# A change to a kernel

A Trainium2 kernel in Tile. Each change is traced through the code before it is run; then its result is given, and at the end why.

## The inputs

From the reference program:

~~~python
kernel_name = 'mk_flamingo_gated_d4_seqx_r8_5b54b5'
~~~

The reference program's inputs, by name, type and shape:

~~~text
x: float32 [32, 128, 128]
ctx_2048: float32 [32, 128, 256]
itok_Bx1_68_817: int32 [32, 1]
mask_BxS2_ik0: int32 [32, 128]
mask_BxS2_if0: int32 [32, 128]
g_xattn: float32 [4]
g_ffn: float32 [4]
L0_xattn_b: float32 [128]
L0_ffn_w1_w: float32 [512, 128]
L0_ffn_w1_s: float32 [512]
L0_ffn_w2_w: float32 [512, 128]
L0_ffn_w2_s: float32 [512]
L0_ffn_h1_w: float32 [512, 512]
L0_ffn_h1_s: float32 [512]
L0_ffn_h2_w: float32 [512, 512]
L0_ffn_h2_s: float32 [512]
L0_ffn_w3_w: float32 [128, 512]
L0_ffn_w3_s: float32 [128]
L1_xattn_w_qkv: float32 [384, 128]
L1_xattn_w_proj: float32 [128, 128]
L1_xattn_b_proj: float32 [128]
L1_ffn_g1: float32 [128]
L1_ffn_g2: float32 [128]
L1_ffn_w_down: float32 [128, 64]
L1_ffn_wq: float32 [64, 64]
L1_ffn_wk: float32 [64, 64]
L1_ffn_wv: float32 [64, 64]
L1_ffn_w_up: float32 [64, 128]
L1_ffn_router_w: float32 [128, 8]
L1_ffn_w1: float32 [8, 128, 256]
L1_ffn_w2: float32 [8, 256, 128]
L1_ffn_w3: float32 [8, 128, 256]
L2_xattn_b: float32 [1]
L2_ffn_gamma: float32 [128]
L2_ffn_beta: float32 [128]
L2_ffn_Wg: float32 [8, 128]
L2_ffn_bg: float32 [8]
L2_ffn_W1: float32 [8, 512, 128]
L2_ffn_b1: float32 [8, 512]
L2_ffn_W2: float32 [8, 128, 512]
L2_ffn_b2: float32 [8, 128]
L3_xattn_W_in: float32 [128, 128]
L3_xattn_b_in: float32 [128]
L3_xattn_g_res: float32 [128]
L3_xattn_g_init: float32 [256]
L3_ffn_w_gate: float32 [512, 128]
L3_ffn_w_up: float32 [512, 128]
L3_ffn_w_down: float32 [128, 512]
~~~

## The kernel

This version passes the check below. Parts that the changes do not touch are left out, as marked.

~~~python
import math
from contextlib import ExitStack
from itertools import chain
import ml_dtypes
import numpy as np
import concourse.bass as bass
import concourse.tile as tile
from concourse import mybir
from concourse._compat import with_exitstack
F32 = mybir.dt.float32
F32R = mybir.dt.float32r
BF = mybir.dt.bfloat16
I32 = mybir.dt.int32
AF = mybir.ActivationFunctionType
ALU = mybir.AluOpType
AX = mybir.AxisListType
PSUM = bass.MemoryType.PSUM
# ... lines 18 to 25 stand in the diff
        self.at, self.n = {}, 0
        for name, w in widths.items():
            self.at[name] = (self.n, w)
            self.n += w
    def __call__(self, t, name, parts=slice(None)):
        a, w = self.at[name]
# ... lines 32 to 50 stand in the diff
    ctx: ExitStack,
    tc: tile.TileContext,
    x: bass.AP,
    ctx_kT: bass.AP,
    ctx_all: bass.AP,
    seq_len: bass.AP,
    mask: bass.AP,
    patch_lens: bass.AP,
    cst_d: bass.AP,
    cbf_d: bass.AP,
    col_d: bass.AP,
# ... lines 62 to 72 stand in the diff
    B = x.shape[0]
    NG = B // NB
    cp = ctx.enter_context(tc.tile_pool(name="const", bufs=1))
    row = cp.tile([P, ROW.n], F32, name="row")
    nc.sync.dma_start(out=row, in_=row_d.partition_broadcast(P))
    seq_i = cp.tile([P, B], I32, name="seq_i")
    nc.sync.dma_start(out=seq_i, in_=seq_len.partition_broadcast(P))
    cst = cp.tile([P, CST.n], F32, name="cst")
    nc.sync.dma_start(out=cst, in_=cst_d)
    col = cp.tile([P, COL.n], F32, name="col")
    nc.sync.dma_start(out=col, in_=col_d)
    cbf = cp.tile([P, CBF.n], BF, name="cbf")
    nc.sync.dma_start(out=cbf, in_=cbf_d)
    dram = ctx.enter_context(tc.tile_pool(name="stacks", bufs=1, space=DRAM))
    xs = []
# ... lines 88 to 92 left out
    def load_weights(stack, cols, src, names, label):
        wp = stack.enter_context(tc.tile_pool(name=label, bufs=1))
        t = wp.tile([P, cols.n], F32, name=label)
        for name in names:
            nc.sync.dma_start(out=cols(t, name), in_=cols(src, name))
        return t
# ... lines 99 to 106 left out
    ident = CST(cst, "ident")
    ones = CST(cst, "ones")
    ident_b = CBF(cbf, "ident")
    ones_b = CBF(cbf, "ones")
    iota_p = CST(cst, "iota_p")
# ... lines 112 to 114 left out
    gates = cp.tile([P, 8], F32, name="gates")
# ... lines 116 to 126 left out
    def split3(hi, mid, lo, src, scratch):
        nc.vector.tensor_copy(hi, src)
        nc.vector.tensor_tensor(scratch, src, hi, ALU.subtract)
        nc.vector.tensor_copy(mid, scratch)
        nc.vector.tensor_tensor(lo, scratch, mid, ALU.subtract)
    bias_rows = {}
    with tc.tile_pool(name="prep", bufs=1) as pp, tc.tile_pool(name="prep_ps", bufs=2, space=PSUM) as ppp:
        for name, bias in (("bias0", bias0), ("bias2", bias2)):
            parts = pp.tile([P, 3, B], BF, tag=f"parts_{name}", name=f"parts_{name}")
            rest = pp.tile([P, B], F32, tag="rest", name=f"rest_{name}")
            split3(parts[:, 0], parts[:, 1], parts[:, 2], bias, rest)
            tp = ppp.tile([3 * B, P], BF, tag="tp", name=f"tp_{name}")
# ... lines 139 to 144 left out
    def rpow(pool, ss, n, eps=EPS):
# ... lines 146 to 149 left out
    def bc(a, n=D):
        return a[:, :, None].to_broadcast([a.shape[0], a.shape[1], n])
# ... lines 152 to 157 left out
    def layernorm(pool, a, tag="y", bufs=None, halves=False):
        s = pool.tile([P, NB], F32, tag="st", name="s")
        nc.vector.tensor_reduce(s, a, AX.X, ALU.add)
        nc.vector.tensor_scalar(s, s, -1.0 / D, None, ALU.mult)
        xc = pool.tile([P, NB, D], F32, tag="scr", name="xc")
        nc.vector.tensor_tensor(xc, a, bc(s), ALU.add)
        r = rms_scale(pool, xc)
        y = pool.tile([P, NB, D], F32, tag=tag, name="y", bufs=bufs)
        if halves:
            for e in range(2):
                nc.vector.tensor_tensor(
                    y[:, :, 64 * e : 64 * (e + 1)].rearrange("p b (h d) -> p b h d", d=8),
                    xc.rearrange("p b (h e d) -> p e b h d", e=2, d=8)[:, e],
                    r[:, :, None, None].to_broadcast([P, NB, 8, 8]), ALU.mult,
                )
        else:
            nc.vector.tensor_tensor(y, xc, bc(r), ALU.mult)
        return y
    def transposed(psum, a, n=D, bufs=None):
        tp = psum.tile([P, NB, P], F32, tag="tp", name="tp", bufs=bufs)
        for b in range(NB):
            nc.tensor.transpose(tp[:n, b, :], a[:, b, :], ident)
        return tp[:n]
    def flat(a):
        return a.rearrange("p b s -> p (b s)")
    def add_gated(xg, i, res):
        nc.vector.scalar_tensor_tensor(flat(xg), flat(res), gates[:, i : i + 1], flat(xg), ALU.mult, ALU.add)
# ... lines 185 to 194 left out
        rest = pool.tile([P, NB * P], F32, tag="rest", name="rest", bufs=1)[:n]
# ... lines 196 to 216 left out
        def __init__(self, pool, psum, avs, H, d, n_keys, bias=None):
            self.pool, self.psum, self.avs, self.bias = pool, psum, avs, bias
            self.H, self.halves = H, max(1, d // 8)
            self.d = d // self.halves
            self.blocks = 4 * self.halves
            self.slots, self.ahead = {}, {}
            for n in ["q"] + [f"k{i}" for i in range(n_keys)]:
                tiles = []
                for i in range(self.N):
                    t = pool.tile([P, self.blocks, NB, P], BF, name=f"stack_{n}{i}", bufs=1)
                    eng = nc.vector if i % 2 == 0 else nc.gpsimd
                    rows = t.rearrange("p m b k -> p (m b k)")
                    eng.memset(rows, 0.0)
                    if n == "q" and bias:
                        eng.memset(rows[64:96], 1.0)
                    if n != "q":
                        eng.memset(rows[96:99], 1.0)
                    tiles.append(t)
                self.slots[n] = [0, tiles]
# ... lines 236 to 266 left out
        def __init__(self):
            self.todo, self.last, self.afters, self.place = [], None, [], [[], []]
        def run(self, parts, before, after):
            for weights, products in parts:
                self.todo.append([weights, products, None])
                self.turn(self.AHEAD)
                next(before, None)
            self.todo[-1][2] = after
            for _ in before:
                pass
# ... lines 277 to 306 left out
    def attention(r, g, q, keys, values, o, following=None, causal=False):
        pool, psum = r.pool, r.psum
# ... lines 309 to 311 left out
        loaded = r.ahead
# ... lines 313 to 326 left out
        def unit(u):
            state = {}
            def maxima(bp):
# ... lines 330 to 359 left out
                if bp == 1:
# ... lines 361 to 363 left out
                    rest = pool.tile([P, 16], F32, tag="mrest", name="mrest")
                    split3(negp[:, 0], negp[:, 1], negp[:, 2], whole, rest)
                    to_place.append(lambda: placed(negp, dq))
            def placed(negp, dq):
                tp = psum.tile([48, P], BF, tag="tp", name="tpn")
                nc.tensor.transpose(tp, negp.rearrange("p c x -> p (c x)"), ident_b)
                rows = pool.tile([48, P], BF, tag="mrows", name="mrows")
                nc.vector.tensor_copy(rows, tp)
                first = 4 * (r.halves - 1)
# ... lines 373 to 375 left out
            def weights(bp):
# ... lines 377 to 391 left out
            def products(bp):
# ... lines 393 to 405 left out
                nc.scalar.copy(flat(ot), av)
                to_finish.append(lambda: normalized(ot))
            def normalized(ot):
                tp = psum.tile([P, NB, 4, 32], F32, tag="tp", name="tpo")
                for b in range(NB):
                    nc.tensor.transpose(tp[:, b].rearrange("p s r -> p (s r)"), ot[:, b, :], ident)
                rd = pool.tile([P, NB, 4], F32, tag="rd", name="rd")
                nc.vector.reciprocal(rd, tp[:, :, :, dv])
                nc.vector.tensor_tensor(
                    o[:, :, 4 * u * dv : 4 * (u + 1) * dv].rearrange("p b (h d) -> p b h d", h=4),
                    tp[:, :, :, 0:dv], rd[:, :, :, None].to_broadcast([P, NB, 4, dv]), ALU.mult,
                )
            return maxima, weights, products
        for u in range(n_units):
            maxima, weights, products = unit(u)
# ... lines 421 to 494 stand in the diff
        pipe = Pipe()
        for g in range(NG):
            pipe.run(attend(g), before(g + 1) if g + 1 < NG else iter(()), lambda g=g: after(g))
        pipe.drain()
    def following(at, g, keys):
        return (lambda: (at[g + 1][0], keys(g + 1))) if g + 1 < NG else None
    def attention_pools(stack, name):
        pool = stack.enter_context(tc.tile_pool(name=name, bufs=2))
        stack.enter_context(nc.allow_low_precision(reason="exact parts"))
        psum = stack.enter_context(tc.tile_pool(name=f"{name}_ps", bufs=2, space=PSUM))
        avs = []
        for i in range(2):
            av = psum.tile([P, 512], F32, name=f"av{i}", bufs=1)
            nc.vector.memset(av, 0.0)
            avs.append(av)
# ... lines 510 to 512 left out
        psum = stack.enter_context(tc.tile_pool(name=f"{name}_ps", bufs=2, space=PSUM))
# ... lines 514 to 521 left out
    with ExitStack() as stack:
        pool, psum, avs = attention_pools(stack, "a0")
        stacks = Stacks(pool, psum, avs, 16, 8, 1, "bias0")
        at0 = {}
        def before(g):
# ... lines 527 to 529 left out
            yield
            q = parts_of(pool, flat(transposed(psum, y)), 16, f"q0_{g}", True, 8 ** -0.5)
            k = parts_of(pool, kT, 16, f"k0_{g}", False)
            ctx_keys.append(k)
# ... lines 534 to 537 left out
            q, k, va, o = at0[g]
            return attention(stacks, g, q, [k], [va], o, following(at0, g, lambda n: [at0[n][1]]))
        def after(g):
            add_gated(xs[g], 0, at0.pop(g)[-1])
            yield
        attention_layer(before, attend, after)
    with ExitStack() as stack:
        pool, psum = mlp_pools(stack, "f0")
        h1 = W0(w0, "h1").rearrange("p (c o) -> p c o", c=4)
        h2 = W0(w0, "h2").rearrange("p (c o) -> p c o", c=4)
        w3 = W0(w0, "w3").rearrange("p (c o) -> p c o", c=4)
        def first(g):
            y = layernorm(pool, xs[g])
            xT = pool.tile([P, NB * P], F32, tag="xT", name="xT")
            nc.vector.tensor_copy(xT, flat(transposed(psum, y)))
            return xT
        after = first(0)
        for g in range(NG):
            xT = after
            after = first(g + 1) if g + 1 < NG else None
            h = pool.tile([P, 4, 512], F32, tag="h", name="h", bufs=4)
            for f in range(4):
                fs = slice(f * P, (f + 1) * P)
                p1 = psum.tile([P, 512], F32, tag="h", name="p1", bufs=4)
                nc.tensor.matmul(p1, lhsT=W0(w0, "w1")[:, fs], rhs=xT, start=True, stop=True)
                p2 = psum.tile([P, 512], F32, tag="h", name="p2", bufs=4)
                nc.tensor.matmul(p2, lhsT=W0(w0, "w2")[:, fs], rhs=xT, start=True, stop=True)
                sil = pool.tile([P, 512], F32, tag="sil", name="sil")
# ... lines 566 to 569 left out
            for wt, sc in ((h1, "h1s"), (h2, "h2s")):
                hn = pool.tile([P, 4, 512], F32, tag="h", name="hn", bufs=4)
                for f in range(4):
                    ph = psum.tile([P, 512], F32, tag="h", name="ph", bufs=4)
                    for c in range(4):
                        nc.tensor.matmul(
                            ph, lhsT=wt[:, c, f * P : (f + 1) * P], rhs=h[:, c, :], start=c == 0, stop=c == 3
# ... lines 577 to 586 left out
    with ExitStack() as stack:
        pool, psum, avs = attention_pools(stack, "a1")
# ... lines 589 to 591 left out
        def before(g):
            y = layernorm(pool, xs[g], bufs=1)
            yield
            xT = pool.tile([P, NB, P], F32, tag="xT", name="xT", bufs=1)
            nc.scalar.copy(xT, transposed(psum, y))
            yield
            pq = psum.tile([P, NB, P], F32, tag="tp", name="pq")
            nc.tensor.matmul(flat(pq), lhsT=qkv[:, 0:128], rhs=flat(xT), start=True, stop=True)
            q = parts_of(pool, flat(pq), 16, f"q1_{g}", True, 8 ** -0.5)
            pk = psum.tile([P, NB, P], F32, tag="tp", name="pk")
# ... lines 602 to 604 left out
            pv = psum.tile([P, NB, D], F32, tag="tp", name="pv")
# ... lines 606 to 614 left out
        def after(g):
            o = at1.pop(g)[-1]
            oT = pool.tile([P, NB, P], F32, tag="oT", name="oT", bufs=1)
            nc.scalar.copy(oT, transposed(psum, o))
            yield
            po = psum.tile([P, NB, D], F32, tag="tp", name="po")
            for b in range(NB):
                nc.tensor.matmul(po[:, b, :], lhsT=oT[:, b, :], rhs=WA(wa, "proj"), start=True, stop=False)
                nc.tensor.matmul(
                    po[:, b, :], lhsT=ones_row, rhs=ROW(row, "b_proj", slice(0, 1)), start=False, stop=True
                )
# ... lines 626 to 635 stand in the diff
            at1f = {}
            def before(g):
                y = layernorm(pool, xs[g], bufs=3)
                yield
                h = pool.tile([P, NB, D], F32, tag="scr", name="h")
                nc.vector.tensor_tensor(h, y, bc(rms_scale(pool, y)), ALU.mult)
                yield
                hT = pool.tile([P, NB, P], F32, tag="scr", name="hT")
                nc.scalar.mul(hT, transposed(psum, h), COL(col, "g1"))
                pc = psum.tile([P, NB, P], F32, tag="tp", name="pc")
                nc.tensor.matmul(flat(pc)[0:64], lhsT=WA(wa, "down"), rhs=flat(hT), start=True, stop=True)
                cT = pool.tile([64, NB, P], F32, tag="cT", name="cT", bufs=1)
                nc.scalar.copy(cT, pc[0:64])
                yield
# ... lines 650 to 653 left out
                        pr = psum.tile([P, NB, P], F32, tag="tp", name="pr")[0:64]
# ... lines 655 to 666 left out
                pv = psum.tile([P, NB, P], F32, tag="tp", name="pv")
# ... lines 668 to 674 left out
            def attend(g):
                q, k, va, o, _ = at1f[g]
                return attention(stacks, g, q, [k], [va], o, following(at1f, g, lambda n: [at1f[n][1]]), causal=True)
            def after(g):
                _, _, _, o, y = at1f.pop(g)
                oT = pool.tile([64, NB, P], F32, tag="oT", name="oT", bufs=1)
                nc.scalar.copy(oT, transposed(psum, o, 64))
                po = psum.tile([P, NB, D], F32, tag="tp", name="po")
                for b in range(NB):
                    nc.tensor.matmul(
                        po[:, b, :], lhsT=oT[:, b, :], rhs=WA(wa, "up", slice(0, 64)), start=True, stop=True
                    )
                x1 = pool.tile([P, NB, D], F32, tag="x1", name="x1", bufs=1)
# ... lines 688 to 739 stand in the diff
                va = augmented(pool, values_of(pool, g), 8, 16, "va", nc.gpsimd.tensor_copy)
                o = pool.tile([P, NB, D], F32, tag="o", name="o", bufs=3)
                at2[g] = q, va, o
            def attend(g):
                q, va, o = at2[g]
                return attention(stacks, g, q, [ctx_keys[g]], [va], o, following(at2, g, lambda n: [ctx_keys[n]]))
            def after(g):
# ... lines 747 to 755 stand in the diff
                pl = psum.tile([P, NB, 8], F32, tag="tp", name="pl")
                for b in range(NB):
                    nc.tensor.matmul(pl[:, b, :], lhsT=fT[:, b, :], rhs=wg, start=True, stop=False)
# ... lines 759 to 801 stand in the diff
        psum = stack.enter_context(tc.tile_pool(name="x3_ps", bufs=2, space=PSUM))
        lens = pool.tile([P, B], F32, tag="lens", name="lens", bufs=1)
        nc.vector.tensor_copy(lens, lens_i)
        pe = psum.tile([P, B], F32, tag="cnt", name="pe", bufs=1)
        nc.tensor.matmul(pe, lhsT=CST(cst, "tri"), rhs=lens, start=True, stop=True)
        ends = pool.tile([P, B], F32, tag="ends", name="ends", bufs=1)
        nc.vector.tensor_scalar(ends, pe, -1.0, None, ALU.add)
        wrap = pool.tile([P, B], F32, tag="wrap", name="wrap", bufs=1)
        nc.vector.tensor_scalar(wrap, ends, 0.0, float(P), ALU.is_lt, ALU.mult)
        nc.vector.tensor_tensor(ends, ends, wrap, ALU.add)
        cnt = psum.tile([P, B], F32, tag="cnt", name="cnt", bufs=1)
        for g in range(NG):
            hot = pool.tile([P, NB, P], BF, tag="hot", name="hot")
            nc.vector.tensor_tensor(
                hot,
                CST(cst, "iota_s")[:, None, :].to_broadcast([P, NB, P]),
                bc(ends[:, g * NB : (g + 1) * NB], P),
                ALU.is_equal,
            )
            for b in range(NB):
                at = g * NB + b
# ... lines 823 to 830 stand in the diff
            nc.gpsimd.tensor_tensor(sq[:, :, 0, :], ck, ck, ALU.mult)
            v = values_of(pool, g)
            nc.gpsimd.tensor_tensor(sq[:, :, 1, :], v, v, ALU.mult)
            ss = pool.tile([P, NB], F32, tag="st", name="ss2")
            nc.vector.tensor_reduce(ss, sq, AX.XY, ALU.add)
            r = rpow(pool, ss, 2 * D)
            u = pool.tile([P, NB, D], F32, tag="u", name="u")
            nc.vector.tensor_tensor(u, ck, bc(r), ALU.mult)
            nc.gpsimd.tensor_tensor(
                u, u, ROW(row, "g_init")[:, None, :].to_broadcast([P, NB, D]), ALU.mult
            )
            pd = psum.tile([P, NB, D], F32, tag="a", name="pd")
            nc.tensor.matmul(flat(pd), lhsT=CST(cst, "decay"), rhs=flat(u), start=True, stop=True)
            dep = pool.tile([P, NB, D], F32, tag="dep", name="dep")
            nc.scalar.copy(dep, pd)
            pg = psum.tile([P, NB, P], F32, tag="a", name="pg")
            for b in range(NB):
                at = g * NB + b
                nc.tensor.matmul(
                    pg[:, b, :], lhsT=bound[:, at : at + 1].to_broadcast([P, P]), rhs=CBF(cbf, "tri"),
                    start=True, stop=True,
                )
# ... lines 853 to 858 stand in the diff
            hT = pool.tile([P, NB, P], F32, tag="hT", name="hT")
            nc.scalar.mul(hT, transposed(psum, h), COL(col, "g_res"))
            po = psum.tile([P, NB, D], F32, tag="y", name="po")
            for b in range(NB):
                nc.tensor.matmul(po[:, b, :], lhsT=hT[:, b, :], rhs=W3(w3, "w_in"), start=True, stop=False)
                nc.tensor.matmul(po[:, b, :], lhsT=pick[:, b, :], rhs=dep[:, b, :], start=False, stop=False)
                nc.tensor.matmul(
                    po[:, b, :], lhsT=ones_row, rhs=ROW(row, "b_in", slice(0, 1)), start=False, stop=True
                )
            add_gated(xs[g], 3, po)
    with ExitStack() as stack:
        stack.enter_context(nc.allow_low_precision(reason="small integers, exact in bfloat16"))
        pool, psum = mlp_pools(stack, "f3")
        names = ("gate", "up", "down")
# ... lines 873 to 907 left out
        def first(g):
            y = layernorm(pool, xs[g])
            q, inv = quantized(y, D, "x")
            tp = psum.tile([P, NB, P], BF, tag="tp", name="tpq")
            for b in range(NB):
                nc.tensor.transpose(tp[:, b, :], q[:, b, :], ident_b)
            qT = pool.tile([P, NB, P], BF, tag="qT", name="qT")
            nc.scalar.copy(qT, tp)
            fg = pool.tile([P, 2, NB], F32, tag="fg", name="fg")
            for i in range(2):
                nc.vector.tensor_scalar(fg[:, i, :], inv, winv[:, i : i + 1], None, ALU.mult)
            h = pool.tile([P, NB, 512], F32, tag="h", name="h")
            for b in range(NB):
                pg = psum.tile([P, 512], F32, tag="h", name="pg", bufs=4)
                nc.tensor.matmul(pg, lhsT=qT[:, b, :], rhs=wq["gate"], start=True, stop=True)
                pu = psum.tile([P, 512], F32, tag="h", name="pu", bufs=4)
                nc.tensor.matmul(pu, lhsT=qT[:, b, :], rhs=wq["up"], start=True, stop=True)
                sil = pool.tile([P, 512], F32, tag="sil", name="sil")
                nc.scalar.activation(sil, pg, AF.Silu, scale=fg[:, 0, b : b + 1])
                nc.vector.scalar_tensor_tensor(
                    h[:, b, :], pu, fg[:, 1, b : b + 1], sil, ALU.mult, ALU.mult
                )
            return h
        h = first(0)
        for g in range(NG):
            after = first(g + 1) if g + 1 < NG else None
# ... lines 934 to 936 left out
            for b in range(NB):
                tp = psum.tile([P, 4, P], BF, tag="tp", name="tph")
# ... lines 939 to 952 left out
def _constants():
    bf = ml_dtypes.bfloat16
    p = np.arange(P)
    r = p % 32
    tri = (p[:, None] <= p[None, :]).astype(np.float32)
    inv_freq = (1.0 / np.float32(10000.0) ** (np.arange(0, 4, 2, dtype=np.float32) / np.float32(4))).astype(np.float32)
    ang = p[None, :].astype(np.float32) * inv_freq[(p % 4) // 2][:, None]
    cos = np.cos(ang.astype(np.float64))
    sin = np.sin(ang.astype(np.float64)) * np.where(p % 2 == 0, -1.0, 1.0)[:, None]
    dt = -math.log(-math.expm1(-0.001))
    lag = p[None, :] - p[:, None]
    decay = np.where(lag >= 0, np.exp(-dt * np.maximum(lag, 0)), 0.0) * math.exp(-0.001)
    def same(a, n):
        return (a[:, None] == np.arange(n)[None, :]).astype(np.float32)
# ... lines 967 to 978 stand in the diff
    return cst, cbf
def _layout(i):
    f = np.float32
    def by_chunk(a):
        return a.reshape(-1, P, a.shape[1]).transpose(1, 0, 2).reshape(P, -1)
    def column(v):
        return v.reshape(-1, P).T
    def rows(a):
        return np.concatenate([a, np.zeros((P - a.shape[0], a.shape[1]), f)]) if a.shape[0] < P else a
    def swapped(w):
# ... lines 989 to 997 stand in the diff
    ])
    cst, cbf = _constants()
    ctx = i["ctx_2048"]
    return dict(
# ... lines 1002 to 1004 left out
        seq_len=i["itok_Bx1_68_817"].reshape(-1),
        mask=i["mask_BxS2_ik0"].T,
        patch_lens=i["mask_BxS2_if0"].T,
        cst=cst,
        cbf=cbf,
        col=pack(
            COL, s1=column(i["L0_ffn_w1_s"]), s2=column(i["L0_ffn_w2_s"]), h1s=column(i["L0_ffn_h1_s"]),
# ... lines 1012 to 1018 stand in the diff
            W0, w1=i["L0_ffn_w1_w"].T, w2=i["L0_ffn_w2_w"].T, h1=by_chunk(i["L0_ffn_h1_w"].T),
            h2=by_chunk(i["L0_ffn_h2_w"].T), w3=by_chunk(i["L0_ffn_w3_w"].T),
        ),
        wa=pack(
            WA, qkv=i["L1_xattn_w_qkv"].T, proj=i["L1_xattn_w_proj"].T, down=i["L1_ffn_w_down"],
# ... lines 1024 to 1043 stand in the diff
    from concourse.bass_utils import run_bass_kernel_spmd as _run
    nc = _bacc.Bacc("TRN2", target_bir_lowering=False, num_devices=1)
    arrays, args = {}, []
    for name, a in _layout({k: np.asarray(v) for k, v in inputs.items()}).items():
        a = np.ascontiguousarray(a)
        arrays[f"in_{name}_dram"] = a
        args.append(nc.dram_tensor(f"in_{name}_dram", a.shape, mybir.dt.from_np(a.dtype), kind="ExternalInput").ap())
    args.append(nc.dram_tensor("out_0_dram", inputs["x"].shape, F32, kind="ExternalOutput").ap())
# ... lines 1052 to 1055 left out
~~~

## The check

Each version is built for the chip and then run in the instruction-level simulator with its race detector on. The run must end, and the outputs must be finite and agree with the reference within bounds. A version can fail by a data race, a semaphore race, a deadlock, NaN or inf, wrong values, a read of memory that it has not written, or a refusal by the build. The simulator fills memory that was never written with NaN and refuses most reads of bytes that still belong to an earlier tile. Tile gives a tile its slot at its first write; tiles of one tag take their slots in the order in which the code first writes them, while other ready work may be reordered; a deadlock over slots is found when the kernel is built.

## Change 1, to the kernel above

~~~diff
--- before.py
+++ after.py
@@ -18,8 +18,12 @@
 DRAM = bass.MemoryType.DRAM
 P = 128
 NB = 4
+E = 8
+SLOTS = 512
+CAP = 4096
 D = 128
 EPS = 1e-5
+MORE = (2 * CAP - E) // SLOTS
 MAGIC = 12582912.0
 class _Cols:
     def __init__(self, **widths):
@@ -32,19 +36,17 @@
         return t[parts, a : a + w]
 CST = _Cols(
     ident=128, cosq=128, sinq=128, cosk=128, sink=128, iota_s=128, decay=128, tri=128, ones=128,
-    iota_p=1, rev=8,
+    iota_p=1, rev=8, room=8,
 )
-CBF = _Cols(ident=128, ones=128, pick=32, causal=128, tri=128)
+CBF = _Cols(ident=128, ones=128, causal=128, tri=128)
 COL = _Cols(
-    s1=4, s2=4, h1s=4, h2s=4, w3s=1, g1=1, g2=1, gamma=1, beta=1, g_res=1, b=1, b1=32,
+    s1=4, s2=4, h1s=4, h2s=4, w3s=1, g1=1, g2=1, gamma=1, beta=1, g_res=1, b=1,
 )
 ROW = _Cols(g_init=128, b_proj=128, b_in=128, bg=8, gates=8, b=1)
 W0 = _Cols(w1=512, w2=512, h1=2048, h2=2048, w3=512)
-W1 = _Cols(
-    w1=2048, w3=2048, w2=2048,
-)
 WA = _Cols(qkv=384, proj=128, down=64, q=64, qs=64, k=64, ks=64, v=64, up=128, router=8)
-W2 = _Cols(w1=4096, w2=4096)
+E1 = _Cols(w1=256, w3=256, w2=256)
+E2 = _Cols(w1=512, w2=512, b1=4, b2=1)
 W3 = _Cols(w_in=128, gate=512, up=512, down=512)
 @with_exitstack
 def tile_flamingo_gated(
@@ -62,11 +64,10 @@
     row_d: bass.AP,
     w0_d: bass.AP,
     wa_d: bass.AP,
-    w1_d: bass.AP,
-    w2_d: bass.AP,
+    e1_d: bass.AP,
+    e2_d: bass.AP,
     w3_d: bass.AP,
     wg_d: bass.AP,
-    b2_d: bass.AP,
     out: bass.AP,
 ):
     nc = tc.nc
@@ -421,74 +422,175 @@
             for bp in range(2):
                 maxima(bp)
                 yield (lambda f=weights, bp=bp: f(bp)), (lambda f=products, bp=bp: f(bp))
-    def top2_gates(pool, logits, gate, eps):
-        def t(tag):
-            return pool.tile([P, NB, 8], F32, tag=tag, name=tag)
-        def s(tag):
-            return pool.tile([P, NB], F32, tag=tag, name=tag)
-        tt = nc.vector.tensor_tensor
-        nm, p, z = s("t_nm"), t("t_p"), s("t_z")
-        nc.vector.tensor_reduce(nm, logits, AX.X, ALU.max, negate=True)
-        tt(p, logits, bc(nm, 8), ALU.add)
-        nc.scalar.activation(p, p, AF.Exp)
-        nc.vector.tensor_reduce(z, p, AX.X, ALU.add)
-        nc.vector.reciprocal(z, z)
-        tt(p, p, bc(z, 8), ALU.mult)
-        rev = CST(cst, "rev")[:, None, :].to_broadcast([P, NB, 8])
-        sels, tops, left = [], [], p
-        for i in range(2):
-            m, sel, r = s(f"t_m{i}"), t(f"t_s{i}"), s("t_r")
-            nc.vector.tensor_reduce(m, left, AX.X, ALU.max)
-            tt(sel, left, bc(m, 8), ALU.is_equal)
-            tt(sel, sel, rev, ALU.mult)
-            nc.vector.tensor_reduce(r, sel, AX.X, ALU.max)
-            tt(sel, sel, bc(r, 8), ALU.is_equal)
-            if i == 0:
-                left = t("t_l")
-                nc.vector.scalar_tensor_tensor(flat(left), flat(sel), -4.0, flat(p), ALU.mult, ALU.add)
-            sels.append(sel)
-            tops.append(m)
-        den = s("t_d")
-        tt(den, tops[0], tops[1], ALU.add)
-        if eps:
-            nc.vector.tensor_scalar(den, den, eps, None, ALU.add)
-        nc.vector.reciprocal(den, den)
-        tt(sels[0], sels[0], sels[1], ALU.add)
-        tt(p, p, sels[0], ALU.mult)
-        tt(gate, p, bc(den, 8), ALU.mult)
-    def gate_rows(pool, psum, keep, gate, name):
-        parts = pool.tile([P, 3, NB * 8], BF, tag="gparts", name="gparts")
-        rest = pool.tile([P, NB * 8], F32, tag="grest", name="grest")
-        split3(parts[:, 0], parts[:, 1], parts[:, 2], flat(gate), rest)
-        tp = psum.tile([96, P], BF, tag="tp", name="tpg")
-        nc.tensor.transpose(tp, parts.rearrange("p a b -> p (a b)"), ident_b)
-        rows = keep.tile([96, P], BF, name=name)
-        nc.vector.tensor_copy(rows, tp)
-        return rows
-    def experts(pool, psum, xT, hidden, w2, n_f, rows):
-        y = psum.tile([P, NB * P], F32, tag="y", name="ye")
-        def first(e):
-            hid = hidden(e, xT)
-            pg = psum.tile([P, NB, P], F32, tag="gate", name="pg", bufs=1)
+    class Routes:
+        def __init__(self, keep, name):
+            self.name = name
+            self.slot = keep.tile([P, NG, 2, NB], I32, name=f"slot_{name}")
+            self.weight = keep.tile([P, NG, 2, NB], F32, name=f"weight_{name}")
+            self.total = keep.tile([P, E], BF, name=f"total_{name}")
+            nc.vector.memset(self.total, 0.0)
+            blocks = E * CAP // SLOTS + 1
+            self.xd = dram.tile([blocks, P, SLOTS // P * D], F32, name=f"xd_{name}")
+            self.yd = dram.tile([blocks, P, SLOTS // P * D], F32, name=f"yd_{name}")
+        def rows(self, t):
+            return t.rearrange("n p (c d) -> (n p c) d", d=D)
+        def take(self, pool, psum, g, logits, rows, gate, eps):
+            def t(tag):
+                return pool.tile([P, NB, E], F32, tag=tag, name=tag)
+            def s(tag):
+                return pool.tile([P, NB], F32, tag=tag, name=tag)
+            tt = nc.vector.tensor_tensor
+            nm, p, z = s("t_nm"), t("t_p"), s("t_z")
+            nc.vector.tensor_reduce(nm, logits, AX.X, ALU.max, negate=True)
+            tt(p, logits, bc(nm, E), ALU.add)
+            nc.scalar.activation(p, p, AF.Exp)
+            nc.vector.tensor_reduce(z, p, AX.X, ALU.add)
+            nc.vector.reciprocal(z, z)
+            tt(p, p, bc(z, E), ALU.mult)
+            rev = CST(cst, "rev")[:, None, :].to_broadcast([P, NB, E])
+            sels = pool.tile([P, 2, NB, E], F32, tag="t_s", name="t_s")
+            tops = pool.tile([P, 2, NB], F32, tag="t_m", name="t_m")
+            left = p
+            for i in range(2):
+                sel, r = sels[:, i], s("t_r")
+                nc.vector.tensor_reduce(tops[:, i], left, AX.X, ALU.max)
+                tt(sel, left, bc(tops[:, i], E), ALU.is_equal)
+                tt(sel, sel, rev, ALU.mult)
+                nc.vector.tensor_reduce(r, sel, AX.X, ALU.max)
+                tt(sel, sel, bc(r, E), ALU.is_equal)
+                if i == 0:
+                    left = t("t_l")
+                    nc.vector.scalar_tensor_tensor(flat(left), flat(sel), -4.0, flat(p), ALU.mult, ALU.add)
+            mine = pool.tile([P, NB, E], BF, tag="t_mine", name="t_mine")
+            tt(mine, sels[:, 0], sels[:, 1], ALU.add)
+            before = pool.tile([P, NB, E], BF, tag="t_bef", name="t_bef")
+            nc.vector.tensor_copy(before[:, 0], self.total)
+            for b in range(1, NB):
+                tt(before[:, b], before[:, b - 1], mine[:, b - 1], ALU.add)
+            tt(self.total, before[:, NB - 1], mine[:, NB - 1], ALU.add)
+            pos = psum.tile([P, NB, E], F32, tag="tp", name="pos")
+            nc.tensor.matmul(flat(pos), lhsT=CBF(cbf, "tri"), rhs=flat(mine), start=True, stop=False)
+            nc.tensor.matmul(flat(pos), lhsT=ones_b, rhs=flat(before), start=False, stop=True)
+            at = t("t_at")
+            tt(at, pos, CST(cst, "room")[:, None, :].to_broadcast([P, NB, E]), ALU.add)
+            tt(sels, sels, at[:, None].to_broadcast([P, 2, NB, E]), ALU.mult)
+            slot = pool.tile([P, 2, NB], F32, tag="t_slot", name="t_slot")
+            nc.vector.tensor_reduce(slot, sels, AX.X, ALU.add)
+            nc.vector.tensor_copy(self.slot[:, g], slot)
             for b in range(NB):
-                at = 8 * b + e
-                nc.tensor.matmul(
-                    pg[:, b, :], lhsT=CBF(cbf, "pick", slice(0, 96))[:, at : at + 1].to_broadcast([96, P]), rhs=rows,
-                    start=True, stop=True,
+                for k in range(2):
+                    ins = nc.gpsimd.indirect_dma_start(
+                        out=self.rows(self.xd), out_offset=bass.IndirectOffsetOnAxis(ap=self.slot[:, g, k, b : b + 1], axis=0),
+                        in_=rows[:, b, :], in_offset=None,
+                    )
+                    tc.declare_no_dep(ins.ins, group=f"rows_{self.name}", reason="no two tokens share a slot")
+                    tc.add_to_no_dep_group(f"rows_{self.name}", ins.ins)
+            den = s("t_d")
+            tt(den, tops[:, 0], tops[:, 1], ALU.add)
+            if eps:
+                nc.vector.tensor_scalar(den, den, eps, None, ALU.add)
+            nc.vector.reciprocal(den, den)
+            nc.vector.scalar_tensor_tensor(
+                self.weight[:, g], tops, gates[:, gate : gate + 1], den[:, None, :].to_broadcast([P, 2, NB]),
+                ALU.mult, ALU.mult,
+            )
+        def tables(self, pool, psum):
+            n = MORE
+            cnt = psum.tile([E, 1], F32, tag="tp", name="cnt")
+            nc.tensor.matmul(cnt, lhsT=self.total, rhs=ones_b[:, 0:1], start=True, stop=True)
+            nx = pool.tile([E, 1], F32, tag="nx", name="nx", bufs=1)
+            nc.vector.tensor_scalar(nx, cnt, 1.0 / SLOTS, 0.5 - 0.5 / SLOTS, ALU.mult, ALU.add)
+            nc.vector.tensor_scalar(nx, nx, MAGIC, -MAGIC, ALU.add, ALU.add)
+            nb = pool.tile([E, 1], BF, tag="nb", name="nb", bufs=1)
+            nc.vector.tensor_scalar(nb, nx, -1.0, 0.0, ALU.add, ALU.max)
+            pe = psum.tile([1, 2, E], F32, tag="tp", name="pe")
+            nc.tensor.matmul(pe[:, 0], lhsT=nb, rhs=CBF(cbf, "tri", slice(0, E))[:, 0:E], start=True, stop=True)
+            nc.tensor.matmul(pe[:, 1], lhsT=nb, rhs=ident_b[0:E, 0:E], start=True, stop=True)
+            ends = pool.tile([1, 2, E], F32, tag="ends", name="ends", bufs=1)
+            nc.vector.tensor_copy(ends, pe)
+            ge = pool.tile([1, n, E], F32, tag="ge", name="ge", bufs=1)
+            iota = CST(cst, "iota_s", slice(0, 1))[:, 0:n]
+            tt = nc.vector.tensor_tensor
+            tt(ge, bc(iota, E), ends[:, 0][:, None, :].to_broadcast([1, n, E]), ALU.is_ge)
+            row = pool.tile([1, 3, n], F32, tag="row", name="row", bufs=1)
+            nc.vector.tensor_reduce(row[:, 0], ge, AX.X, ALU.add)
+            tt(ge, ge, ends[:, 1][:, None, :].to_broadcast([1, n, E]), ALU.mult)
+            nc.vector.tensor_reduce(row[:, 1], ge, AX.X, ALU.add)
+            tt(row[:, 1], iota, row[:, 1], ALU.subtract)
+            nc.vector.tensor_scalar(row[:, 2], row[:, 0], float(CAP // SLOTS), 1.0, ALU.mult, ALU.add)
+            tt(row[:, 1], row[:, 1], row[:, 2], ALU.add)
+            nc.vector.tensor_scalar(row[:, 1], row[:, 1], float(E * CAP // SLOTS), None, ALU.min)
+            nc.vector.tensor_scalar(row[:, 0], row[:, 0], float(E - 1), None, ALU.min)
+            table = pool.tile([1, 2, n], I32, tag="table", name="table", bufs=1)
+            nc.vector.tensor_copy(table, row[:, 0:2])
+            return table
+        def run(self, pool, psum, weights, cols, turned, hidden, n_f, finish):
+            def static(i):
+                return slice(i * (CAP // SLOTS), i * (CAP // SLOTS) + 1), slice(i, i + 1)
+            def dynamic(i):
+                vals = [
+                    nc.values_load(
+                        table[0:1, k, i : i + 1], engines=[mybir.EngineType.SP], min_val=0, max_val=top,
+                        skip_runtime_bounds_check_because="bounded where the table is made",
+                    )
+                    for k, top in ((1, E * CAP // SLOTS), (0, E - 1))
+                ]
+                return bass.ds(vals[0], 1), bass.ds(vals[1], 1)
+            def load(i):
+                block, e = static(i) if i < E else dynamic(i - E)
+                w = pool.tile([P, cols.n], F32, tag="w", name="w", bufs=3)
+                nc.sync.dma_start(out=w, in_=weights[e].rearrange("o p n -> (o p) n"))
+                xt = pool.tile([P, SLOTS // P, D], F32, tag="xt", name="xt", bufs=3)
+                nc.sync.dma_start(
+                    out=xt.rearrange("p c d -> p (c d)"), in_=self.xd[block].rearrange("o p n -> (o p) n")
                 )
-            nc.vector.tensor_tensor(hid, hid, flat(pg)[:, None, :].to_broadcast([P, n_f, NB * P]), ALU.mult)
-            return hid
-        hid = first(0)
-        for e in range(8):
-            after = first(e + 1) if e < 7 else None
-            for f in range(n_f):
-                nc.tensor.matmul(
-                    y, lhsT=w2(e, f), rhs=hid[:, f, :], start=e == f == 0, stop=e == 7 and f == n_f - 1
-                )
-            hid = after
-        yT = pool.tile([P, NB, P], F32, tag="yT", name="yT")
-        nc.scalar.copy(flat(yT), y)
-        return transposed(psum, yT, bufs=1)
+                return block, w, xt
+            def first(i):
+                block, w, xt = loaded.pop(i)
+                xT = pool.tile([P, SLOTS], F32, tag="xT", name="xT")
+                turned(xT, flat(transposed(psum, xt)))
+                return block, w, hidden(w, xT)
+            def second(block, w, hid):
+                y = psum.tile([P, SLOTS], F32, tag="y", name="ye", bufs=1)
+                w2 = cols(w, "w2").rearrange("p (f d) -> p f d", d=D)
+                for f in range(n_f):
+                    nc.tensor.matmul(y, lhsT=w2[:, f, :], rhs=hid[:, f, :], start=f == 0, stop=f == n_f - 1)
+                yT = pool.tile([P, NB, P], F32, tag="yT", name="yT")
+                finish(flat(yT), w, y)
+                return block, yT
+            def third(block, yT):
+                yt = pool.tile([P, NB, D], F32, tag="yt", name="yt")
+                nc.vector.tensor_copy(yt, transposed(psum, yT))
+                nc.sync.dma_start(out=self.yd[block].rearrange("o p n -> (o p) n"), in_=flat(yt))
+            n = E + MORE
+            loaded = {0: load(0), 1: load(1)}
+            table = self.tables(pool, psum)
+            hid, done = first(0), None
+            for i in range(n):
+                if i + 2 < n:
+                    loaded[i + 2] = load(i + 2)
+                after = first(i + 1) if i + 1 < n else None
+                if done:
+                    third(*done)
+                done = second(*hid)
+                hid = after
+            third(*done)
+        def fetch(self, pool, g):
+            got = pool.tile([P, 2, NB, D], F32, tag="got", name="got")
+            for b in range(NB):
+                for k in range(2):
+                    nc.gpsimd.indirect_dma_start(
+                        out=got[:, k, b, :], out_offset=None, in_=self.rows(self.yd),
+                        in_offset=bass.IndirectOffsetOnAxis(ap=self.slot[:, g, k, b : b + 1], axis=0),
+                    )
+            return got
+        def add(self, g, got):
+            for b in range(NB):
+                for k in range(2):
+                    nc.vector.scalar_tensor_tensor(
+                        xs[g][:, b, :], got[:, k, b, :], self.weight[:, g, k, b : b + 1], xs[g][:, b, :],
+                        ALU.mult, ALU.add,
+                    )
     def attention_layer(before, attend, after):
         for _ in before(0):
             pass
@@ -626,10 +728,8 @@
             add_gated(xs[g], 1, po)
             yield
         attention_layer(before, attend, after)
+    routes1 = Routes(cp, "r1")
     with ExitStack() as outer:
-        keep = outer.enter_context(tc.tile_pool(name="keep1", bufs=1))
-        w1 = load_weights(outer, W1, w1_d, W1.at, "w1")
-        tTs, gts = [], []
         with ExitStack() as stack:
             pool, psum, avs = attention_pools(stack, "a1f")
             stacks = Stacks(pool, psum, avs, 16, 4, 1)
@@ -688,52 +788,48 @@
                 nc.vector.tensor_tensor(x1, po, y, ALU.add)
                 add_gated(xs[g], 5, x1)
                 yield
-                t = pool.tile([P, NB, D], F32, tag="ta", bufs=1, name="t")
+                t = pool.tile([P, NB, D], F32, tag="ta", name="t")
                 nc.vector.tensor_tensor(t, x1, bc(rms_scale(pool, x1)), ALU.mult)
                 yield
-                tT = keep.tile([P, NB, P], F32, name=f"tT_{g}")
+                tT = pool.tile([P, NB, P], F32, tag="tT", name="tT", bufs=1)
                 nc.scalar.mul(tT, transposed(psum, t), COL(col, "g2"))
                 pl = psum.tile([P, NB, 8], F32, tag="tp", name="pl")
                 for b in range(NB):
                     nc.tensor.matmul(pl[:, b, :], lhsT=tT[:, b, :], rhs=WA(wa, "router"), start=True, stop=True)
-                gt = pool.tile([P, NB, 8], F32, tag="gt", name="gt")
-                top2_gates(pool, pl, gt, 0.0)
-                yield
-                tTs.append(tT)
-                gts.append(gate_rows(pool, psum, keep, gt, f"gates_{g}"))
+                routes1.take(pool, psum, g, pl, t, 5, 0.0)
                 yield
             attention_layer(before, attend, after)
         with ExitStack() as stack:
             pool, psum = mlp_pools(stack, "f1")
-            ew1 = W1(w1, "w1").rearrange("p (e f) -> p e f", e=8)
-            ew3 = W1(w1, "w3").rearrange("p (e f) -> p e f", e=8)
-            ew2 = W1(w1, "w2").rearrange("p (e f d) -> p e f d", e=8, f=2)
-            def swiglu(e, xT):
-                hid = pool.tile([P, 2, 512], F32, tag="hid", name="hid", bufs=3)
+            def turned(xT, tp):
+                nc.scalar.mul(xT, tp, COL(col, "g2"))
+            def swiglu(w, xT):
+                hid = pool.tile([P, 2, SLOTS], F32, tag="hid", name="hid", bufs=3)
                 for f in range(2):
                     fs = slice(f * P, (f + 1) * P)
-                    p1 = psum.tile([P, 512], F32, tag="h", name="p1", bufs=4)
-                    nc.tensor.matmul(p1, lhsT=ew1[:, e, fs], rhs=flat(xT), start=True, stop=True)
-                    p3 = psum.tile([P, 512], F32, tag="h", name="p3", bufs=4)
-                    nc.tensor.matmul(p3, lhsT=ew3[:, e, fs], rhs=flat(xT), start=True, stop=True)
-                    sil = pool.tile([P, 512], F32, tag="sil", name="sil", bufs=3)
+                    p1 = psum.tile([P, SLOTS], F32, tag="h", name="p1", bufs=4)
+                    nc.tensor.matmul(p1, lhsT=E1(w, "w1")[:, fs], rhs=xT, start=True, stop=True)
+                    p3 = psum.tile([P, SLOTS], F32, tag="h", name="p3", bufs=4)
+                    nc.tensor.matmul(p3, lhsT=E1(w, "w3")[:, fs], rhs=xT, start=True, stop=True)
+                    sil = pool.tile([P, SLOTS], F32, tag="sil", name="sil", bufs=3)
                     nc.scalar.activation(sil, p1, AF.Silu)
                     nc.vector.tensor_tensor(hid[:, f, :], p3, sil, ALU.mult)
                 return hid
-            for g in range(NG):
-                add_gated(xs[g], 5, experts(pool, psum, tTs[g], swiglu, lambda e, f: ew2[:, e, f, :], 2, gts[g]))
+            def finish(yT, w, y):
+                nc.scalar.copy(yT, y)
+            routes1.run(pool, psum, e1_d, E1, turned, swiglu, 2, finish)
+    routes2 = Routes(cp, "r2")
     with ExitStack() as outer:
-        keep = outer.enter_context(tc.tile_pool(name="keep2", bufs=1))
-        w2 = keep.tile([P, 4096], F32, name="w2")
-        nc.sync.dma_start(out=w2, in_=W2(w2_d, "w1"))
-        b2 = keep.tile([NB * 8, NB * D], F32, name="b2")
-        nc.sync.dma_start(out=b2, in_=b2_d)
-        fTs, gts = [], []
         with ExitStack() as stack:
             pool, psum, avs = attention_pools(stack, "a2")
             stacks = Stacks(pool, psum, avs, 8, 16, 1, "bias2")
-            at2 = {}
+            at2, gots = {}, {}
             def before(g):
+                if g == 0:
+                    gots[0] = routes1.fetch(pool, 0)
+                if g + 1 < NG:
+                    gots[g + 1] = routes1.fetch(pool, g + 1)
+                routes1.add(g, gots.pop(g))
                 y = layernorm(pool, xs[g], halves=True)
                 yield
                 q = parts_of(pool, flat(transposed(psum, y)), 16, f"q2_{g}", True, 0.25)
@@ -747,9 +843,10 @@
                 add_gated(xs[g], 2, at2.pop(g)[-1])
                 y = layernorm(pool, xs[g], tag="y2", bufs=1)
                 yield
-                yn = layernorm(pool, y, tag="yn", bufs=1)
+                yn = layernorm(pool, y, tag="yn", bufs=2)
+                add_gated(xs[g], 6, y)
                 yield
-                fT = keep.tile([P, NB, P], F32, name=f"fT_{g}")
+                fT = pool.tile([P, NB, P], F32, tag="fT", name="fT", bufs=1)
                 nc.vector.tensor_scalar(
                     flat(fT), flat(transposed(psum, yn)), COL(col, "gamma"), COL(col, "beta"), ALU.mult, ALU.add
                 )
@@ -759,43 +856,25 @@
                     nc.tensor.matmul(
                         pl[:, b, :], lhsT=ones_row, rhs=ROW(row, "bg", slice(0, 1)), start=False, stop=True
                     )
-                gt = pool.tile([P, NB, 8], F32, tag="gt", name="gt")
-                top2_gates(pool, pl, gt, 1e-8)
-                yield
-                pgt = psum.tile([P, P], F32, tag="tp", name="pgt")
-                nc.tensor.transpose(pgt[: NB * 8], gt.rearrange("p b e -> p (b e)"), ident)
-                gT = pool.tile([NB * 8, P], F32, tag="gT", name="gT", bufs=1)
-                nc.scalar.copy(gT, pgt[: NB * 8])
-                fTs.append(fT)
-                gts.append(gate_rows(pool, psum, keep, gt, f"gates2_{g}"))
-                yield
-                pb2 = psum.tile([P, NB, D], F32, tag="tp", name="pb2")
-                nc.tensor.matmul(flat(pb2), lhsT=gT, rhs=b2, start=True, stop=True)
-                res = pool.tile([P, NB, D], F32, tag="res", name="res", bufs=1)
-                nc.vector.tensor_tensor(res, pb2, y, ALU.add)
-                add_gated(xs[g], 6, res)
+                routes2.take(pool, psum, g, pl, yn, 6, 1e-8)
                 yield
             attention_layer(before, attend, after)
         with ExitStack() as stack:
             pool, psum = mlp_pools(stack, "f2")
-            gw1 = w2.rearrange("p (e f) -> p e f", e=8)
-            down = pool.tile([P, 4096], F32, name="down", bufs=1)
-            for e in range(8):
-                at = slice(512 * e, 512 * (e + 1))
-                nc.sync.dma_start(out=down[:, at], in_=W2(w2_d, "w2")[:, at])
-            gw2 = down.rearrange("p (e f d) -> p e f d", e=8, f=4)
-            def gelu(e, xT):
-                hid = pool.tile([P, 4, 512], F32, tag="hid", name="hid", bufs=3)
+            def turned(xT, tp):
+                nc.vector.tensor_scalar(xT, tp, COL(col, "gamma"), COL(col, "beta"), ALU.mult, ALU.add)
+            def gelu(w, xT):
+                hid = pool.tile([P, 4, SLOTS], F32, tag="hid", name="hid", bufs=3)
                 for f in range(4):
-                    ph = psum.tile([P, 512], F32, tag="h", name="ph", bufs=4)
+                    ph = psum.tile([P, SLOTS], F32, tag="h", name="ph", bufs=4)
                     nc.tensor.matmul(
-                        ph, lhsT=gw1[:, e, f * P : (f + 1) * P], rhs=flat(xT), start=True, stop=True
+                        ph, lhsT=E2(w, "w1")[:, f * P : (f + 1) * P], rhs=xT, start=True, stop=True
                     )
-                    at = 4 * e + f
-                    nc.scalar.activation(hid[:, f, :], ph, AF.Gelu, bias=COL(col, "b1")[:, at : at + 1])
+                    nc.scalar.activation(hid[:, f, :], ph, AF.Gelu, bias=E2(w, "b1")[:, f : f + 1])
                 return hid
-            for g in range(NG):
-                add_gated(xs[g], 6, experts(pool, psum, fTs[g], gelu, lambda e, f: gw2[:, e, f, :], 4, gts[g]))
+            def finish(yT, w, y):
+                nc.scalar.activation(yT, y, AF.Identity, bias=E2(w, "b2"))
+            routes2.run(pool, psum, e2_d, E2, turned, gelu, 4, finish)
     w3 = load_weights(ctx, W3, w3_d, W3.at, "w3")
     with ExitStack() as stack:
         pool = stack.enter_context(tc.tile_pool(name="x3", bufs=2))
@@ -823,8 +902,11 @@
                 nc.tensor.matmul(cnt[:, at : at + 1], lhsT=hot[:, b, :], rhs=ones_b[:, 0:1], start=True, stop=True)
         bound = pool.tile([P, B], BF, tag="bound", name="bound", bufs=1)
         nc.vector.tensor_scalar(bound, cnt, 1.0, None, ALU.min)
+        after = routes2.fetch(pool, 0)
         for g in range(NG):
             bs = slice(g * NB, (g + 1) * NB)
+            got = after
+            after = routes2.fetch(pool, g + 1) if g + 1 < NG else None
             ck = pool.tile([P, NB, D], F32, tag="ck", name="ck", bufs=3)
             nc.sync.dma_start(out=ck, in_=ctx_all[bs, :, 0:D].rearrange("b s d -> s b d"))
             sq = pool.tile([P, NB, 2, D], F32, tag="sq2", name="sq2")
@@ -853,6 +935,7 @@
             pick = pool.tile([P, NB, P], F32, tag="pick", name="pick")
             nc.vector.tensor_scalar(flat(pick), flat(pg), -1.0, 0.0, ALU.add, ALU.max)
             nc.vector.tensor_scalar(flat(pick), flat(pick), float(P - 1), iota_p, ALU.min, ALU.is_equal)
+            routes2.add(g, got)
             y = layernorm(pool, xs[g])
             h = pool.tile([P, NB, D], F32, tag="h", name="h")
             nc.vector.tensor_tensor(h, y, bc(rms_scale(pool, y)), ALU.mult)
@@ -967,12 +1050,12 @@
     parts = dict(
         ident=np.eye(P), cosq=0.5 * cos, sinq=0.5 * sin, cosk=cos, sink=sin,
         iota_s=np.tile(p, (P, 1)), decay=decay, tri=tri, ones=np.ones((P, P)), iota_p=p[:, None],
-        rev=np.tile(8 - np.arange(8), (P, 1)),
+        rev=np.tile(8 - np.arange(8), (P, 1)), room=np.tile(CAP * np.arange(E) - 1, (P, 1)),
     )
     cst = np.concatenate([np.asarray(parts[n], np.float32) for n in CST.at], axis=1)
     later = np.where(p[None, :] > p[:, None], -1e30, 0.0)
     parts = dict(
-        ident=np.eye(P), ones=np.ones((P, P)), pick=same(np.where(p < 96, r, -1), 32),
+        ident=np.eye(P), ones=np.ones((P, P)),
         causal=later, tri=tri,
     )
     cbf = np.concatenate([np.asarray(parts[n], np.float32).astype(bf) for n in CBF.at], axis=1)
@@ -989,9 +1072,6 @@
         return w.reshape(64, 16, 4)[:, :, [1, 0, 3, 2]].reshape(64, 64)
     def pack(cols, **parts):
         return np.ascontiguousarray(np.concatenate([rows(parts[n]) for n in cols.at], axis=1))
-    b2 = np.zeros((NB, 8, NB, D), f)
-    for b in range(NB):
-        b2[b, :, b, :] = i["L2_ffn_b2"]
     row = np.concatenate([
         i["L3_xattn_g_init"][:D], i["L1_xattn_b_proj"], i["L3_xattn_b_in"], i["L2_ffn_bg"],
         i["g_xattn"], i["g_ffn"], i["L2_xattn_b"],
@@ -1012,7 +1092,7 @@
             h2s=column(i["L0_ffn_h2_s"]), w3s=column(i["L0_ffn_w3_s"]),
              g1=column(i["L1_ffn_g1"]), g2=column(i["L1_ffn_g2"]),
             gamma=column(i["L2_ffn_gamma"]), beta=column(i["L2_ffn_beta"]), g_res=column(i["L3_xattn_g_res"]),
-            b=column(i["L0_xattn_b"]), b1=column(i["L2_ffn_b1"].reshape(-1)),
+            b=column(i["L0_xattn_b"]),
         ),
         row=row,
         w0=pack(
@@ -1024,20 +1104,23 @@
             q=i["L1_ffn_wq"], qs=swapped(i["L1_ffn_wq"]), k=i["L1_ffn_wk"],
             ks=swapped(i["L1_ffn_wk"]), v=i["L1_ffn_wv"], up=i["L1_ffn_w_up"], router=i["L1_ffn_router_w"],
         ),
-        w1=pack(
-            W1, w1=i["L1_ffn_w1"].transpose(1, 0, 2).reshape(P, -1), w3=i["L1_ffn_w3"].transpose(1, 0, 2).reshape(P, -1),
-            w2=by_chunk(i["L1_ffn_w2"].reshape(-1, D)),
+        e1=np.concatenate(
+            [i["L1_ffn_w1"], i["L1_ffn_w3"], i["L1_ffn_w2"].reshape(E, 2, P, D).transpose(0, 2, 1, 3).reshape(E, P, -1)],
+            axis=2,
         ),
-        w2=pack(
-            W2, w1=i["L2_ffn_W1"].transpose(2, 0, 1).reshape(P, -1),
-            w2=by_chunk(i["L2_ffn_W2"].transpose(0, 2, 1).reshape(-1, D)),
+        e2=np.concatenate(
+            [
+                i["L2_ffn_W1"].transpose(0, 2, 1),
+                i["L2_ffn_W2"].transpose(0, 2, 1).reshape(E, 4, P, D).transpose(0, 2, 1, 3).reshape(E, P, -1),
+                i["L2_ffn_b1"].reshape(E, 4, P).transpose(0, 2, 1), i["L2_ffn_b2"][:, :, None],
+            ],
+            axis=2,
         ),
         w3=pack(
             W3, w_in=i["L3_xattn_W_in"].T, gate=i["L3_ffn_w_gate"].T, up=i["L3_ffn_w_up"].T,
             down=by_chunk(i["L3_ffn_w_down"].T),
         ),
         wg=i["L2_ffn_Wg"].T,
-        b2=b2.reshape(NB * 8, NB * D),
     )
 def kernel(**inputs):
     import concourse.bacc as _bacc
~~~

### Trace

1. The diff in order.
   - Constants: `E=8`, `SLOTS=512`, `CAP=4096`, `MORE=(8192-8)//512=15`. `CST` gains `room`, `pick` and `b1` go, `W1` and `W2` become per-expert `E1` (768 columns) and `E2` (1029).
   - `top2_gates`, `gate_rows` and `experts` are replaced by `Routes`: SBUF `slot`, `weight`, `total`; DRAM `xd`, `yd`; methods `take`, `tables`, `run`, `fetch`, `add`.
   - a1f: `tT` moves to the pool, tag `ta` loses `bufs=1`, `routes1.take`. f1: `routes1.run`.
   - a2: `fetch` and `add` in `before`, `yn` gets two slots, `fT` moves to the pool, `routes2.take`. f2: `routes2.run`.
   - x3: `fetch` and `add` of `routes2`.
   - Host: `room`, `e1`, `e2`, with the `b2` block removed.

2. Slot numbers. `CBF tri` has p <= q, so the first matmul into `pos` gives an inclusive rank inside the 128 tokens; the second adds all earlier groups through `ones_b` and `before`. `room` is 4096*e - 1. The first token of expert 0 gets 1 - 1 = 0, the first of expert 3 gets 12288. `before` and `total` hold small per-partition counts, exact in bf16, initialised by `nc.vector.memset(self.total, 0.0)`. Slots are below 32768, exact in fp32, and converted to I32. Scatter indices are unique, which the Trainium skill (DMA: Bandwidth & Descriptors) demands.

3. Block layout. `rows` reads "(n p c) d", so slot = 512n + 4p + c. `load` brings `xt[p, c, d]`; the transpose makes column 128c + p; the second transpose restores [p, c, d], and `yd` is stored the same way. Weights: `E1` order w1, w3, w2 matches the concatenate; `E2` is 512 + 512 + 4 + 1 = 1029, matching. This layout is consistent.

4. `tables`. For count 0: 0.499 rounds to 0; 1: 0.501 to 1; 512: 1.499 to 1; 513: 1.501 to 2. `nb` is max(ceil - 1, 0). `ge` marks experts whose extra blocks have ended; the sum is the expert, the weighted sum is its start. With extra blocks [1,1,...], i=0 gives e=0, block 0 - 0 + 0*8 + 1 = 1; i=1 gives e=1, block 1 - 1 + 9 = 9. After the last extra block e=8 gives at least 65, cut to 64 by `ALU.min` with `float(E * CAP // SLOTS)`; the expert is cut to 7. `xd` has 8*4096/512 + 1 = 65 blocks, so 64 is in bounds.

5. Is 15 enough? The sum of ceil(n/512) - 1 over experts with 8192 assignments is at most (8192 - 8)/512 = 15.98, so 15; empty experts only lower the need for extra blocks by their unused floor. With 6 empty experts, the other two have at most 4096 tokens each, so fewer. Enough, provided there are 4096 tokens, which `CAP` implies.

6. PSUM in f1: `h` 4, `y` 1 and `tp` 2 by the two-slot default the pools show; the old `gate` bank is gone. `cnt` and `pe` reuse `tp` one after the other, each small. `mlp_pools` is left out, but nothing new beyond these tags is asked. VectorE ops with PSUM inputs each have one: `at` takes `pos` plus SBUF `room`.

7. Slots in `run`: i=0 has w0, w1, loads w2. i=1 loads w3, which needs w0, whose last reader is `second` in i=0, already written. In the last trips i=21 and 22 no load is made beyond 22. `xt` frees after its transposes. `hid` has three slots for two live. No cycle.

8. `got` has two slots. `before(0)` fetches 0 and 1, then `add(0)`; `before(1)` fetches 2 after `add(0)` is written. x3: `fetch(1)` at g=0, `add(0)`, then `fetch(2)`. This closes too.

9. Ordering of the scatters: `declare_no_dep` groups only scatters into `xd`; the later `self.xd[block]` load is not in the group, so the dependency on the scatters stays. How far the declaration reaches, for instance to `rows`, is builder behaviour not printed. `yd` stores through runtime blocks, repeated on 64, all come from SP through ordinary tracked accesses.

10. Who writes the bytes `load` reads? `xd` is created by `dram.tile([blocks, P, ...])`, and the only writer in the printed code is the indirect scatter in `take`, one 128-float row per assignment. No memset or zero DMA exists for `xd`; the only memset in `__init__` is on `total`. `run` then loads `self.xd[block]` whole: 512 rows.
    - Trip 0: block 0, expert 0. Rows beyond expert 0's count would be unwritten if it has fewer than 512 tokens.
    - Dynamic trips: the last block of each expert is full only if its count is a multiple of 512. With counts such as 1024 + 37, rows 37 to 511 of its third block have no writer.
    - Spare trips: block 64 starts at row 32768, while the highest slot is 7*4096 + 4095 = 32767. No scatter ever reaches it, yet `load` names it for every unused table entry.

11. Can no such block be read? That would need exactly 15 extra blocks and all last blocks full. The total capacity of 23 blocks is 23*512 = 11776 rows, and only 8192 rows are scattered. So at least 3584 loaded rows per route have no writer (rereads of block 64 included), whatever the routing.

12. Where do those bytes go? They pass through `xt`, the fp32 transpose, `swiglu` and `AF.Silu`. Columns are tokens, so in the matmuls the poison stays in its own column, and `fetch` only reads rows with a slot. Final outputs could therefore stay finite if the transpose passes values unchanged. Still, the memory is NaN by the check's rule and it is consumed by engine instructions, so the read itself is a listed failure regardless of the final use.

13. Weighing. Indices, slots, banks and ordering hold as printed. The certain fault is `load` reading `xd` rows never written, on every schedule, first in f1. It would show as a never-written read, with NaN on the way as the neighbouring description. The forecast is a failure from unwritten memory; the remaining doubt is whether DRAM scratch is policed like SBUF.

Verdict before the run: it reads memory that it has not written, or goes out of bounds (chance of passing: 30 in 100).

### Result

The version produced NaN or inf.

~~~text
NonfiniteError: xd_r1_9288 has 4864 nan elements, 7.421875%
~~~

## Trying a fix

Step 10 already found this fault: `xd_r1` has no writer but the scatters in `take`, while `load` copies whole blocks. One block is 128*512 = 65536 elements; 4864 of them are the printed 7.421875%, and 4864/128 = 38 rows that no token filled.

~~~diff
--- before.py
+++ after.py
@@ -432,4 +432,11 @@
             blocks = E * CAP // SLOTS + 1
             self.xd = dram.tile([blocks, P, SLOTS // P * D], F32, name=f"xd_{name}")
+            with tc.tile_pool(name=f"zero_{name}", bufs=1) as zp:
+                zero = zp.tile([P, SLOTS // P * D], F32, name=f"zeros_{name}")
+                nc.vector.memset(zero, 0.0)
+                nc.sync.dma_start(
+                    out=self.xd.rearrange("n p f -> p n f"),
+                    in_=zero[:, None, :].to_broadcast([P, blocks, SLOTS // P * D]),
+                )
             self.yd = dram.tile([blocks, P, SLOTS // P * D], F32, name=f"yd_{name}")
         def rows(self, t):
~~~

Every row of all 65 blocks, block 64 included, holds zero before a scatter lands, for both routes, so each `load` reads finite data. The zeroing DMA is outside the no-dependency group, so the scatters should wait for it. Risks are how far `declare_no_dep` reaches, the repeated source of the DMA, and a check of the whole `yd` at `fetch`, where unused blocks stay unwritten. The temporary pool adds 2 KiB per partition. A pass is somewhat likelier than not. Chance of passing: 66 in 100.

The patched version passed the check.

The run confirms that zeroing `xd` before the scatters ends the NaN and that the repeated source of the DMA builds; it was not run on a chip. The patch cures the fault, for both routes. By the tracked order that the try relies on, the scatters wait for the fill of all 65 blocks, full ones too; how far `declare_no_dep` reaches is not printed. `yd` needs no fill, since `fetch` names only rows that `third` stored, and the forecast's worry about it did not come true.

## Why change 1 failed

The deciding rule is the check's: memory that was never written holds NaN, so a buffer filled by rows and read by blocks needs a writer for the rest. Before the change `experts` took `tT` and `fT` from SBUF, each written whole, and no scratch buffer stood between.

On a chip the padding would be old HBM contents, and `fetch` reads only rows with a slot. Whether a stale NaN spreads across `transposed` is not settled here, so harm is unclear (not run).

The trace in hindsight. The forecast had the right cause, but the failure was reported as NaN, not as the never-written read that step 13 expected. Step 10 decided it.

Step 13's "It would show as a never-written read" is false: the check reported NaN elements. Step 5's "empty experts only lower the need for extra blocks" is false of its bound: one empty expert raises it to (8192 - 7)/512 = 15.99, though it still floors to 15.

Step 11's 11776 - 8192 = 3584 recounts correctly, given 8192 assignments, a number inferred from `CAP`. Step 6 leaned on the left-out `mlp_pools`; step 12 on a conditional about the transpose. The result settles step 13's doubt: unwritten DRAM scratch is caught here, through its NaN fill. The patched version passed with its slots, banks and tables as the change wrote them, which agrees with steps 2, 4 and 7.

To carry over. When a change scatters rows into a DRAM scratch buffer and reads back fixed-size blocks, compare the rows read with the rows written and find the line that fills the padding. In this simulator an unfilled DRAM row read as float shows up as NaN at use.
